# A change to a kernel

A Trainium2 kernel in raw Bass. Each change is traced through the code before it is run; then its result is given, and at the end why.

## The inputs

From the reference program:

~~~python
kernel_name = 'mk_decoder_preln_d2_seqx_r4_38a69a'
~~~

The reference program's inputs, by name, type and shape:

~~~text
x: float32 [8, 256, 256]
ctx_768: float32 [8, 256, 192]
L0_attn_Wq: float32 [4, 256, 256]
L0_attn_bq: float32 [4, 256]
L0_attn_Wk: float32 [4, 256, 256]
L0_attn_bk: float32 [4, 256]
L0_attn_Wv: float32 [4, 256, 256]
L0_attn_bv: float32 [4, 256]
L0_attn_Wo: float32 [4, 256, 256]
L0_attn_bo: float32 [4, 256]
L0_attn_W1: float32 [4, 256, 1024]
L0_attn_b1: float32 [4, 1024]
L0_attn_W2: float32 [4, 1024, 256]
L0_attn_b2: float32 [4, 256]
L0_attn_g1: float32 [4, 256]
L0_attn_be1: float32 [4, 256]
L0_attn_g2: float32 [4, 256]
L0_attn_be2: float32 [4, 256]
L0_attn_gf: float32 [256]
L0_attn_bef: float32 [256]
L0_xattn_Wv: float32 [128, 256]
L0_xattn_bv: float32 [128]
L0_xattn_Wt: float32 [128, 192]
L0_xattn_bt: float32 [128]
L0_ffn_gate_w: float32 [256, 8]
L0_ffn_w0: float32 [256, 256]
L0_ffn_b0: float32 [256]
L0_ffn_w1: float32 [256, 256]
L0_ffn_b1: float32 [256]
L1_attn_in_proj_w: float32 [1024, 256]
L1_attn_in_proj_b: float32 [1024]
L1_attn_conv_w: float32 [512, 1, 4]
L1_attn_conv_b: float32 [512]
L1_attn_x_proj_w: float32 [96, 512]
L1_attn_dt_proj_w: float32 [512, 64]
L1_attn_dt_proj_b: float32 [512]
L1_attn_out_proj_w: float32 [256, 512]
L1_attn_out_proj_b: float32 [256]
L1_attn_A_log: float32 [512, 16]
L1_attn_D: float32 [512]
L1_xattn_Wq: float32 [256, 512]
L1_xattn_Wk: float32 [192, 512]
L1_xattn_Wv: float32 [192, 512]
L1_xattn_Wo: float32 [512, 256]
L1_xattn_bo: float32 [256]
L1_ffn_Wr: float32 [256, 8]
L1_ffn_br: float32 [8]
L1_ffn_W1: float32 [8, 256, 1024]
L1_ffn_b1: float32 [8, 1024]
L1_ffn_W2: float32 [8, 1024, 256]
L1_ffn_b2: float32 [8, 256]
~~~

## The kernel

This version passes the check below. Parts that the changes do not touch are left out, as marked.

~~~python
import numpy as np
import concourse.bass as bass
from concourse import mybir
from contextlib import ExitStack
F32 = mybir.dt.float32
BF16 = mybir.dt.bfloat16
I32 = mybir.dt.int32
I16 = mybir.dt.int16
ALU = mybir.AluOpType
ACT = mybir.ActivationFunctionType
AX = mybir.AxisListType.X
P = 128
B, S, D = 8, 256, 256
N = B * S
NT = N // P
KC = D // P
PAIRS = B // 2
TT = 4
W = TT * P
L, H, HD, FF = 4, 16, 16, 1024
FM = FF // P
VA = 32
LN_EPS, ATT_EPS = 1e-5, 1e-6
HX, CT, E0 = 128, 192, 8
DI, NS, DTR, KCONV = 512, 16, 64, 4
BC = 2 * NS
IC = DI // P
NG = 2
UNITS = NS // NG * IC
QH, QD = 8, 64
QI = QH * QD
QC = QI // P
NE, EF, CAP = 8, 1024, N * 2 // 8
# ... lines 34 to 47 left out
LAST_SLOTS = (9, 12, 15, 18, 21, 24, 27, 30)
HEAD = "AAAAAAVVAAVVVVVAA"
HEAD_A, HEAD_V = HEAD.count("A"), HEAD.count("V")
LATE, LATE_X = 10, 2
C_ID, C_TRI, C_STRICT, C_ONES, C_BD = 0, 128, 256, 384, 512
# ... lines 53 to 73 left out
class Steps:
    def __init__(self, eng, sem):
        self.eng, self.sem, self.base, self.n = eng, sem, 0, 0
    def loop(self, it, per):
        self.enter()
        self.per = per
# ... lines 80 to 91 left out
    def passed(self, count):
        self.eng.wait_ge(self.sem, count)
# ... lines 94 to 118 left out
    body(PAIRS - 1, PAIRS - 2, None)
    body(None, PAIRS - 1, None)
def begun(p, q):
    if p is not None:
# ... lines 123 to 130 stand in the diff
    def __call__(self, *shape, rows=P):
        n = int(np.prod(shape))
        part = self.tile[0:rows, self.at:self.at + n]
        self.at += n
# ... lines 135 to 139 left out
def decoder(nc, t, out):
    ctx = ExitStack()
    def sem(name):
        return ctx.enter_context(nc.semaphore(name))
    ts = bass.ts
    ARENA = 51 * 1024 + 576
    arena = ctx.enter_context(nc.sbuf_tensor("arena", [P, ARENA], F32))
    keep = Arena(arena, 0)
    xst = keep(NT, D)
    hst = keep(NT, D)
    const = keep(C_ALL)
    stats, mv, ve, rstd = keep(TT, 6), keep(TT, 2), keep(TT), keep(TT)
    lgall = keep(NT, 8)
    ident, tri = const[:, C_ID:C_ID + P], const[:, C_TRI:C_TRI + P]
    strict, ones = const[:, C_STRICT:C_STRICT + P], const[:, C_ONES:C_ONES + P]
# ... lines 155 to 158 left out
    wq, wk, wv, wo = a(KC, D), a(KC, D), a(KC, D), a(KC, D)
# ... lines 160 to 180 left out
    w_in, w_xp, w_dt, w_out = a(KC, 2 * DI), a(IC, DTR + BC), a(DI), a(IC, D)
# ... lines 182 to 189 left out
    r_pair, r_r = rows2[:, 4 * D:6 * D], rows2[:, 6 * D:6 * D + NE]
# ... lines 191 to 193 left out
    last_kT, last_vv = a(QC, W), a(TT, QI)
# ... lines 195 to 203 left out
        first = 0 if p is None else PAIRS - 2
# ... lines 205 to 209 left out
    zs, xs, dt, dtx = a(IC, W), a(IC, W), a(IC, W), a(IC, W)
# ... lines 211 to 225 left out
    mx, nm, sm = a(4, 2), a(4, 2), a(TT, QH)
    pexp, pT = [a(2, S) for _ in range(2)], [a(4, P) for _ in range(2)]
    at2, at2T = a(QI), a(QC, P)
# ... lines 229 to 237 left out
    above, level = a(NT, NE, NE), a(NT, NE, NE)
    cnt, sel, top = a(NT, NE), a(NT, NE), [a(NT, NE) for _ in range(2)]
    picked, before, rank = a(NT, NE), a(NT, NE), a(NT, NE)
    lt, rk, base, over = ([a(NT) for _ in range(2)] for _ in range(4))
    tags = [a(NT, 2) for _ in range(2)]
    gate = [one[:, :, 1] for one in tags]
    gexp = a(NT)
    into = [a(NT).bitcast(I32) for _ in range(2)]
    slot_tags, slot_rows = [a(TT, 2) for _ in range(2)], [a(TT).bitcast(I32) for _ in range(2)]
    weights_at = a.at
    w1e, w2e = [a(KC, EF) for _ in range(2)], [a(EF // P, D) for _ in range(2)]
    b1e, b2e = [a(EF // P) for _ in range(2)], [a(D) for _ in range(2)]
    xg, xgT, gTe, ye = [a(TT, D) for _ in range(2)], a(KC, W), a(EF // P, W), [a(TT, D) for _ in range(2)]
    assert a.at <= ARENA, a.at
    rows_to = nc.dram_tensor("rows_to_experts", (NE * CAP, D), F32, kind="Internal").ap()
    bc_rows = nc.dram_tensor("bc_rows", (BC, W), F32, kind="Internal").ap()
    tags_to = nc.dram_tensor("tags_to_experts", (NE * CAP, 2), F32, kind="Internal").ap()
    pa = [ctx.enter_context(nc.psum_tensor(f"pa{i}", [P, 512], F32)) for i in range(4)]
    pt = [ctx.enter_context(nc.psum_tensor(f"pt{i}", [P, 512], F32)) for i in range(2)]
# ... lines 257 to 267 stand in the diff
    const_in, x_in = sem("const_in"), [sem(f"x_in{p}") for p in range(PAIRS)]
    qkv_w_in, wo_in, w1_in, w2_in = sem("qkv_w_in"), sem("wo_in"), sem("w1_in"), sem("w2_in")
    bvo_in, ln1_in, ln2_in = sem("bvo_in"), sem("ln1_in"), sem("ln2_in")
    dve_step, pool_step, act_step = sem("dve_step"), sem("pool_step"), sem("act_step")
# ... lines 272 to 289 left out
    late_done, late_out, tail_tr = sem("late_done"), sem("late_out"), sem("tail_tr")
    v2_done, v2_out = sem("v2_done"), sem("v2_out")
    proj_added = sem("proj_added")
    in_done, in_out, conv_ready, xs_ready, xp_done, xp_out = (
        sem(n) for n in ("in_done", "in_out", "conv_ready", "xs_ready", "xp_done", "xp_out"))
    dtp_done, soft_ready, dt_ready, bc_kept = (sem(n) for n in ("dtp_done", "soft_ready", "dt_ready", "bc_kept"))
    rows_in, starts_ready = [sem(f"rows_in{j}") for j in range(2)], sem("starts_ready")
    da_ready, scan_done, hc_ready, ysum_done, yg_ready, proj_done = (
        sem(n) for n in ("da_ready", "scan_done", "hc_ready", "ysum_done", "yg_ready", "proj_done"))
    s2_done, nm_ready, pexp_ready = (sem(n) for n in ("s2_done", "nm_ready", "pexp_ready"))
    pT_done, pT_out, av2_done, at2_ready, wo2_done = (sem(n) for n in ("pT_done", "pT_out", "av2_done", "at2_ready", "wo2_done"))
    route_done, wo2_out = sem("route_done"), sem("wo2_out")
# ... lines 302 to 305 left out
    logits_ready, sel_ready, rank_done, lt_ready, gexp_ready, places_ready = (
        sem(n) for n in ("logits_ready", "sel_ready", "rank_done", "lt_ready", "gexp_ready", "places_ready"))
    scattered, tr3_done, tr3_out, up3_done, gelu3_ready = (sem(n) for n in ("scattered", "tr3_done", "tr3_out", "up3_done", "gelu3_ready"))
# ... lines 309 to 325 left out
    def _(sp):
# ... lines 327 to 330 left out
        def layer_weights(l, first):
# ... lines 332 to 341 left out
            sp.dma_start(vecs[:, V_BV:V_G1, :], t["rows"][l, V_BV:V_G1].partition_broadcast(P)).then_inc(bvo_in, 16)
# ... lines 343 to 345 left out
            sp.dma_start(vecs[:, V_G1:V_B2, :], t["rows"][l, V_G1:V_B2].partition_broadcast(P)).then_inc(ln1_in, 16)
# ... lines 347 to 353 left out
            sp.dma_start(vecs[:, V_B2:, :], t["rows"][l, V_B2:].partition_broadcast(P)).then_inc(ln2_in, 16)
# ... lines 355 to 412 left out
        for one in tags:
# ... lines 414 to 420 left out
        sp.wait_ge(scattered, 16 * 2 * NT)
        for j in range(2):
            expert_rows(j, j)
        sp.wait_ge(tags_sent, 16 * 2 * NT)
# ... lines 425 to 432 left out
    def _(pool):
# ... lines 434 to 503 left out
        def send_rows(first, end, places):
# ... lines 505 to 507 left out
            for i in range(first, end):
                if places == 1:
                    pool.wait_ge(av2_done, 16 * (PAIRS - 1) + i + 5)
                for k in range(2):
                    nc.gpsimd.indirect_dma_start(
                        out=rows_to, out_offset=bass.IndirectOffsetOnAxis(ap=into[k][:, i:i + 1], axis=0), in_=hst[:, i, :], in_offset=None,
                        bounds_check=NE * CAP - 1, oob_is_err=False).then_inc(scattered, 16)
# ... lines 515 to 542 left out
        for i in range(NT):
            for k in range(2):
                nc.gpsimd.indirect_dma_start(
                    out=tags_to, out_offset=bass.IndirectOffsetOnAxis(ap=into[k][:, i:i + 1], axis=0), in_=tags[k][:, i, :], in_offset=None,
                    bounds_check=NE * CAP - 1, oob_is_err=False).then_inc(tags_sent, 16)
# ... lines 548 to 558 left out
        for j in range(2):
            pool.wait_ge(ye_added[j], 16 * TT * (NE // 2))
    @block.scalar
    def _(act):
        def layer(n, attn, ffn, end, after):
            m = n - 1
            def input_evacuated(n, k):
                act.wait_ge(ht_done, 2 * n + k + 1)
                nc.scalar.copy(hT[:, k, :], po[k][:, :]).then_inc(ht_out, 1)
# ... lines 568 to 576 left out
            if ffn:
                for s in range(2):
                    act.wait_ge(ytr_done, 2 * m + s + 1)
                    nc.scalar.copy(yT[:, :, s * S:(s + 1) * S], pt[s][:, :].rearrange("p (k t) -> p k t", k=KC)).then_inc(ytr_out, 1)
# ... lines 581 to 584 left out
            for half in range(2):
                if ffn:
                    for i in range(FM // 2 * half, FM // 2 * (half + 1)):
                        act.wait_ge(up_done, FM * m + i + 1)
                        nc.scalar.activation(gT[:, i, :], pa[(i + 2) % 4][:, :], ACT.Gelu, bias=b1[:, i:i + 1]).then_inc(gelu_ready, 1)
                if attn and half == 0:
                    for c in range(KC):
                        act.wait_ge(den_done, 2 * n + c + 1)
                        nc.scalar.activation(rden[:, c, :], pt[c][:, :], ACT.Copy, bias=ATT_EPS).then_inc(den_out, 1)
            def scores_copied(s):
# ... lines 595 to 597 left out
                for g in range(4):
                    act.wait_ge(sc_done, 4 * (BLOCKS * n + block) + g + 1)
                    nc.scalar.copy(scm[:, (4 * block + g) % SLOTS, :, :], pa[g][:, :].rearrange("p (h q) -> p h q", h=4)).then_inc(sco_ready, 1)
# ... lines 601 to 610 left out
        def last_layer_and_first_head(head):
            m = LAST - 1
            def gelu(i):
                act.wait_ge(up_done, FM * m + i + 1)
                nc.scalar.activation(gT[:, i, :], pa[(i + 2) % 4][:, :], ACT.Gelu, bias=b1[:, i:i + 1]).then_inc(gelu_ready, 1)
            act.wait_ge(r1_ready, 2 * LAST)
            head(2)
            for s in range(2):
                act.wait_ge(ytr_done, 2 * m + s + 1)
                nc.scalar.copy(yT[:, :, s * S:(s + 1) * S], po[s][:, :].rearrange("p (k t) -> p k t", k=KC)).then_inc(ytr_out, 1)
# ... lines 621 to 641 left out
        def mixer(p, q, n, head_alone=False):
# ... lines 643 to 689 left out
            def x_half(c):
                act.wait_ge(in_done, 8 * n + c + 1)
                a_(xpad[:, c, :, 3:3 + S], x_banks[c][:, :].rearrange("p (s t) -> p s t", s=2), ACT.Identity,
                   bias=in_b[:, c:c + 1]).then_inc(in_out, 1)
            def z_half(c):
                act.wait_ge(in_done, 8 * n + IC + c + 1)
                a_(zs[:, c, :], z_banks[c][:, :], ACT.Silu, bias=in_b[:, IC + c:IC + c + 1]).then_inc(in_out, 1)
# ... lines 697 to 699 left out
            def late(k, dst, bank):
                act.wait_ge(late_done, LATE * tails + LATE_X * ends + k + 1)
# ... lines 702 to 704 left out
                nc.scalar.copy(dst, bank).then_inc(late_out, 1)
# ... lines 706 to 728 left out
            drain = 2 if at.lone else 0
            def value_out(m):
                act.wait_ge(v2_done, TT * q + m + 1)
                nc.scalar.copy(vv[:, m, :], value_banks[m][:, :]).then_inc(v2_out, 1)
            def last_out(k):
                if k < QC:
                    late(k, last_kT[:, k, :], bank_head)
                else:
                    act.wait_ge(v2_done, TT * p + k - QC + 1)
                    nc.scalar.copy(last_vv[:, k - QC, :], bank_head[:, :]).then_inc(v2_out, 1)
            def cross(i):
                if i % 2 == 0 and 1 <= i // 2 <= 16:
                    u = i // 2 - 1
                    tile, h0 = u // 4, 4 * (u % 4 // 2) + u % 2
# ... lines 743 to 751 left out
                if i % 2 == 1 and 0 <= (i - 3 - drain) // 2 < 16:
# ... lines 753 to 756 left out
                    nc.scalar.copy(pT[u % 2], at.tr[u % 2][:, :].rearrange("p (b i) -> p b i", b=4)).then_inc(pT_out, 1)
                if i % 8 == 3 + drain and i >= 11:
                    act.wait_ge(at2T_done, 4 * q + (i - 11 - drain) // 8 + 1)
                    nc.scalar.copy(at2T, at.rows[:, :].rearrange("p (k t) -> p k t", k=QC)).then_inc(at2T_out, 1)
            if p is not None:
                step.at(ACT_STEPS * p + 2)
                for i in range(UNITS):
# ... lines 764 to 771 left out
                    if n is None and i - 2 in LAST_SLOTS:
                        last_out(LAST_SLOTS.index(i - 2))
                    if n is not None:
                        head(i)
            elif n is None:
                for i in range(CROSS_SLOTS):
                    cross(i)
                    if i == 8:
                        top_gates(0, NT - TT, 1)
# ... lines 781 to 791 left out
            if n is not None:
                x_half(1)
                x_half(2)
                if p is not None:
# ... lines 796 to 801 stand in the diff
                conv_silu(1)
                conv_silu(2)
                if p is not None:
                    act.wait_ge(yg_ready, IC * p + IC)
# ... lines 806 to 808 left out
                nc.scalar.copy(dtr_bc, xp_bank[0:DTR + BC, :]).then_inc(xp_out, 1)
# ... lines 810 to 815 left out
                for half in halves:
                    a_(soft_e[:, half], soft_e[:, half], ACT.Exp, scale=-1.0).then_inc(soft_e_ready, 1)
# ... lines 818 to 821 left out
                for s in range(2):
                    late(s, xrT[:, :, s * S:(s + 1) * S], route_banks[s])
            if n is not None:
                for k, half in enumerate(halves):
# ... lines 826 to 833 stand in the diff
                    late(routed + 4 + s, xnT[:, :, s * S:(s + 1) * S], late_banks[s])
            if n is not None:
                step.at(ACT_STEPS * n)
                decay_value(0, decay_steps(0, decay_exp(0, n), n))
# ... lines 838 to 840 left out
            if n is None:
                for s in range(2):
                    late((LATE if p is not None else 0) + s, xrT[:, :, s * S:(s + 1) * S], route_banks[s])
        last_layer_and_first_head(mixer(None, None, 0, True))
        ssm_and_cross(act, mixer)
        top_gates(NT - TT, NT, 2)
        with act.Fori(0, NE // 2) as q:
            for j in range(2):
                for s in range(2):
                    act.wait_ge(tr3_done, 4 * q + 2 * j + s + 1)
                    nc.scalar.copy(xgT[:, :, s * S:(s + 1) * S], pt[s][:, :].rearrange("p (k t) -> p k t", k=KC)).then_inc(tr3_out, 1)
                act.wait_ge(we_in[j], 64 * q + 64)
                for m in range(EF // P):
                    act.wait_ge(up3_done, 16 * q + 8 * j + m + 1)
                    a_(gTe[:, m, :], pa[m % 4][:, :], ACT.Gelu, bias=b1e[j][:, m:m + 1]).then_inc(gelu3_ready, 1)
    @block.vector
    def _(dve):
# ... lines 858 to 894 left out
        def end_added(pair, group):
            dve.wait_ge(rstd_ready, group)
            rows, old = hst[:, ts(pair, TT), :], xst[:, ts(pair, TT), :]
# ... lines 898 to 903 left out
        def layer(n, attn, ffn, end, after, head=None):
# ... lines 905 to 920 left out
            def capped(j):
                dve.wait_ge(qk_done, 4 * n + j + 1)
                v.tensor_scalar(expq[:, j, :], pa[(j + 2) % 4][:, :], qkb[:, j:j + 1], 0.0, ALU.add, ALU.min).then_inc(min_ready, 1)
# ... lines 924 to 975 left out
            def mask_scores(tile):
# ... lines 977 to 979 left out
                for g in range(4):
                    dve.wait_ge(sc_done, 4 * (BLOCKS * n + block) + g + 1)
                    v.tensor_tensor(scm[:, (4 * block + g) % SLOTS, :, :], pa[g][:, :].rearrange("p (h q) -> p h q", h=4),
                                    tri.unsqueeze(1).broadcast_to([P, 4, P]), ALU.mult).then_inc(scm_ready, 1)
# ... lines 984 to 987 left out
            def ffn_residual(s):
                dve.wait_ge(down_done, 2 * m + s + 1)
                dve.wait_ge(yb_ready, 2 * m + s + 1)
                v.tensor_tensor(two(r1, s), po[s][:, :].rearrange("p (t d) -> p t d", t=2), two(yb, s), ALU.add).then_inc(down_out, 1)
# ... lines 992 to 1041 left out
        def compared(first, end):
            n = end - first
            lg = lgall[:, first:end, :]
            one, other = lg.unsqueeze(2).broadcast_to([P, n, NE, NE]), lg.unsqueeze(3).broadcast_to([P, n, NE, NE])
            mask = const[:, C_LOWER:C_LOWER + NE * NE].rearrange("p (e f) -> p e f", e=NE).unsqueeze(1).broadcast_to([P, n, NE, NE])
# ... lines 1047 to 1055 left out
        def chosen(first, end):
# ... lines 1057 to 1060 left out
            for k in range(2):
                step.after(v.tensor_tensor(picked[:, at], top[k][:, at], lgall[:, at], ALU.mult))
                step.after(v.tensor_reduce(lt[k][:, at], picked[:, at], AX, ALU.add))
            v.tensor_tensor(gexp[:, at], lt[1][:, at], lt[0][:, at], ALU.subtract).then_inc(lt_ready, 1)
            slots = slot0.unsqueeze(1).broadcast_to([P, end - first, NE])
            for k in range(2):
                step.after(v.tensor_tensor(picked[:, at], top[k][:, at], slots, ALU.mult))
# ... lines 1068 to 1074 stand in the diff
                step.after(v.tensor_tensor(before[:, i, :], total[:, i - 1, :], before[:, i - 1, :], ALU.add))
            at = slice(first, end)
            step.after(v.tensor_tensor(rank[:, at], pa[0][:, 0:NT * NE].rearrange("p (t e) -> p t e", t=NT)[:, at], before[:, at], ALU.add))
        def placed(first, end):
            at = slice(first, end)
            for k in range(2):
                step.after(v.tensor_tensor(picked[:, at], top[k][:, at], rank[:, at], ALU.mult))
                step.after(v.tensor_reduce(rk[k][:, at], picked[:, at], AX, ALU.add))
                step.after(v.tensor_scalar(over[k][:, at], rk[k][:, at], float(CAP), float(NE * CAP), ALU.is_ge, ALU.mult))
# ... lines 1084 to 1087 left out
        def weighed(first, end, ready):
            at = slice(first, end)
            dve.wait_ge(gexp_ready, ready)
            dve.wait_ge(tokens_in, 32)
# ... lines 1092 to 1099 stand in the diff
                counted(0, NT - TT)
            if i == 4:
                chosen(0, NT - TT)
            if i == 6:
                ranked(0, NT - TT, 1)
            if i == 8:
                placed(0, NT - TT)
            if i == 10:
                weighed(0, NT - TT, 1)
        def mixer(p, q, n, head_alone=False):
# ... lines 1110 to 1120 left out
            drain = 2 if at.lone else 0
            def wide(r, n):
                return r.unsqueeze(1).broadcast_to([P, n, r.shape[1]])
            def rows_of(pair):
                return [xst[:, bass.ds(pair * TT + i, 1), :].rearrange("p a d -> p (a d)") for i in range(TT)]
# ... lines 1126 to 1140 left out
            def inverse(count, norm):
                dve.wait_ge(head_a, HEAD_A * n + count)
# ... lines 1143 to 1152 left out
            def gate_logits():
                gates = part(10)[:, 0:TT * E0].rearrange("p (t e) -> p t e", t=TT)
                step.after(v.tensor_reduce(gmax, gates, AX, ALU.max))
                v.tensor_tensor(lg, gates, gmax.unsqueeze(2).broadcast_to([P, TT, E0]), ALU.subtract).then_inc(head_v, 1)
# ... lines 1157 to 1215 left out
            def cross(i):
                if i % 2 == 0 and i // 2 < 16:
                    u = i // 2
                    dve.wait_ge(s2_done, 16 * q + u + 1)
                    step.after(v.tensor_reduce(mx[:, u % 4, :], at.score[u % 2][:, :].rearrange("p (b j) -> p b j", b=2), AX, ALU.max))
                    v.tensor_scalar(nm[:, u % 4, :], mx[:, u % 4, :], -SCALE, None, ALU.mult).then_inc(nm_ready, 1)
                if i % 8 == 0 and i >= 8:
# ... lines 1223 to 1229 stand in the diff
                    row_of = xst[:, bass.ds(q * TT + tile, 1), :].rearrange("p a d -> p (a d)")
                    dve.wait_ge(wo2_done, 4 * q + tile + 1)
                    if tile == 0:
                        dve.wait_ge(xc_ready, q + 1)
                    v.tensor_tensor(row_of, at.out[:, 0:D], row_of, ALU.add).then_inc(wo2_out, 1)
            def drive(i):
# ... lines 1236 to 1240 left out
                v.tensor_tensor(uh[i % len(uh)], dtx[:, c, :].unsqueeze(1).broadcast_to([P, NG, W]), Bs[g % 2], ALU.mult).then_inc(u_ready, 1)
# ... lines 1242 to 1256 left out
            def convolved(c):
                dve.wait_ge(in_out, 8 * n + c + 1)
# ... lines 1259 to 1269 left out
            def step_sizes():
                halves = [slice(0, IC // 2), slice(IC // 2, IC)]
                for k, half in enumerate(halves):
                    dve.wait_ge(soft_e_ready, 2 * n + k + 1)
                    v.tensor_scalar(soft_d[:, half], soft_e[:, half], 1.0, None, ALU.add).then_inc(soft_u_ready, 1)
# ... lines 1275 to 1280 left out
                for k, half in enumerate(halves):
                    dve.wait_ge(soft_ready, 2 * n + k + 1)
                    step.after(v.scalar_tensor_tensor(soft_l[:, half], soft_d[:, half], 1.0, soft_l[:, half], ALU.is_gt, ALU.mult))
                    v.tensor_tensor(dt[:, half], dt[:, half], soft_l[:, half], ALU.add).then_inc(dt_ready, 1)
                    dve.wait_ge(dt_ready, 2 * n + k + 1)
                    v.tensor_tensor(dtx[:, half], dt[:, half], xs[:, half], ALU.mult).then_inc(dtx_ready, 1)
# ... lines 1287 to 1298 left out
            if p is not None:
                for c in range(IC):
                    dve.wait_ge(ysum_done, UNITS * p + UNITS - IC + c + 1)
                    step.after(v.scalar_tensor_tensor(dtx[:, c, :], xs[:, c, :], skip[:, c:c + 1], pa[c][:, :], ALU.mult, ALU.add))
                    v.tensor_tensor(dtx[:, c, :], dtx[:, c, :], zs[:, c, :], ALU.mult).then_inc(yg_ready, 1)
# ... lines 1304 to 1310 left out
                    end_statistics(PAIRS - 1)
                    end_added(PAIRS - 1, GROUPS + 3)
            if p is not None:
                rows, pair = rows_of(p), xst[:, ts(p, TT), :]
# ... lines 1315 to 1321 stand in the diff
                statistics(rows)
            if q is not None:
                cross(UNITS + 3 + drain)
                dve.wait_ge(wo2_out, 4 * q + 4)
                step.apart(v.tensor_tensor(xst[:, ts(q, TT), :], xst[:, ts(q, TT), :], wide(r_xo, TT), ALU.add))
            if p is not None:
                if q is not None:
                    dve.wait_ge(tail_tr, p)
                scaled(tail_group + 1, rows, xnt).then_inc(xn_ready, 1)
# ... lines 1331 to 1333 left out
                for c in range(IC):
                    dve.wait_ge(abs_ready, IC * n + c + 1)
                    v.tensor_scalar(dt[:, c, :], dt_banks[c][:, :], dt_b[:, c:c + 1], 0.0, ALU.add, ALU.max).then_inc(relu_ready, 1)
            if q is not None:
# ... lines 1338 to 1347 stand in the diff
            assert step.n == want, (step.n, want)
        layer(LAST, None, (L - 1, PAIRS - 1), PAIRS - 2, None, mixer(None, None, 0, True))
        step.at(L * PAIRS * (ATTN_STEPS + FFN_STEPS) + (PAIRS - 1) * END_STEPS)
        dve.wait_ge(h_ready, LAYERS_DONE)
# ... lines 1352 to 1354 left out
        dve.wait_ge(logits_ready, PAIRS)
        compared(NT - TT, NT)
        counted(NT - TT, NT)
        chosen(NT - TT, NT)
        ranked(NT - TT, NT, 2)
        placed(NT - TT, NT)
        weighed(NT - TT, NT, 2)
        def experts_out(q, first):
            for j in range(2):
# ... lines 1364 to 1366 left out
                def evicted(s):
                    dve.wait_ge(down3_done[j], 2 * q + s + 1)
                    v.tensor_tensor(two(ye[j], s), po[s][:, :].rearrange("p (t d) -> p t d", t=2),
                                    b2e[j].unsqueeze(1).broadcast_to([P, 2, D]), ALU.add).then_inc(down3_out[j], 1)
# ... lines 1371 to 1392 left out
    def _(pe):
        mm = nc.tensor.matmul
# ... lines 1395 to 1397 left out
        def layer(n, attn, ffn, end, after):
# ... lines 1399 to 1416 left out
            def weigh(block):
                s, part = block // 3, block % 3
                keys_of, half_of = 2 * s + part // 2, (part + 1) // 2
                for c in range(KC):
                    for odd in range(2):
                        for j in range(4):
# ... lines 1423 to 1428 left out
                            last = mm(pt[s][ts(j, VA), c * S + half_of * P:c * S + (half_of + 1) * P], vpad[:, keys_of, at:at + VA],
                                      scm[:, (4 * block + j) % SLOTS, 2 * c + odd, :], start=part == 0 and c == 0 and odd == 0, stop=True,
                                      skip_group_check=True, tile_position=(0, VA * j))
                last.then_inc(av_done, 1)
            def denominators():
                pe.wait_ge(reach_ready, n + 1)
                for c in range(KC):
                    mm(pt[c][:, :], head_block, reach[:, c, :], start=True, stop=True).then_inc(den_done, 1)
# ... lines 1437 to 1549 left out
        def last_layer_and_first_head(head):
# ... lines 1551 to 1568 left out
            for s in range(2):
                pe.wait_ge(y_ready, 2 * m + s + 1)
                for k in range(KC):
                    for i in range(2):
                        last = transposed(po[s][:, ts(2 * k + i, P)], y[:, 2 * s + i, ts(k, P)])
# ... lines 1574 to 1599 left out
            head(23)
            head(24)
        flat_sel = sel.rearrange("p t e -> p (t e)")
        def ranks(first, end, ready):
# ... lines 1604 to 1610 stand in the diff
            turns = (bank_head,) if p is not None else pt
            tT, vT, tsq, vsq, tn, eb = similarity_tiles(p)
            at = cross_banks(p, n)
            ahead = 1 if at.lone else 0
            def part(u):
                free = HEAD[:max(u - len(turns) + 1, 0)]
                if "A" in free:
                    pe.wait_ge(head_a, HEAD_A * n + free.count("A"))
                if "V" in free:
                    pe.wait_ge(head_v, HEAD_V * n + free.count("V"))
                return turns[u % len(turns)][:, :]
            def text():
                bank = part(0)
                pe.wait_ge(ctxn_in, 32 * n + 32)
                mm(bank, w_st[:, 0, :], ctxN, start=True, stop=False)
                mm(bank, w_st[DTR:P, 1, :], ctxN_more, start=False, stop=True).then_inc(head_done, 1)
            def text_norm():
                bank = part(1)
                pe.wait_ge(head_a, HEAD_A * n + 1)
                mm(bank, ones, tsq, start=True, stop=True).then_inc(head_done, 1)
# ... lines 1631 to 1698 left out
            def state_sum(i):
                g, c = i // IC, i % IC
                pe.wait_ge(hc_ready, UNITS * p + i + 1)
                for n in range(NG):
                    last = mm(pa[c][:, :], ident, uh[i % len(uh)][:, n, :], start=g == 0 and n == 0, stop=g == NS // NG - 1 and n == NG - 1)
                last.then_inc(ysum_done, 1)
            def scores2(u, banks=at.score, keys=last_kT if at.lone else kT):
                tile, j, e = u // 4, u % 4 // 2, u % 2
                if u > ahead:
                    pe.wait_ge(pexp_ready, 16 * q + u - ahead)
                if not at.lone and u >= 6 and u % 4 == 2:
                    pe.wait_ge(wo2_out, 4 * q + u // 4)
                for b in range(2):
                    last = mm(banks[u % 2][:, b * S:(b + 1) * S], qT[ts(e, QD), 2 * j + b, ts(tile, P)],
                              keys[ts(e, QD), 2 * j + b, (tile // 2) * S:(tile // 2 + 1) * S], start=True, stop=True)
                last.then_inc(s2_done, 1)
            def weights_transposed(u):
                pe.wait_ge(pexp_ready, 16 * q + u + 1)
                if u > ahead:
                    pe.wait_ge(pT_out, 16 * q + u - ahead)
                if not at.lone and u >= 5 and u % 4 == 1:
                    pe.wait_ge(at2T_out, 4 * q + u // 4)
                if at.lone and u == 0:
                    pe.wait_ge(v2_out, TT * q + TT)
                if not at.lone and u in (2, 3):
                    pe.wait_ge(v2_out, TT * q + u + 1)
                for b in range(2):
                    for k in range(2):
                        last = transposed(at.tr[u % 2][:, ts(2 * b + k, P)], pexp[u % 2][:, b, ts(k, P)])
                last.then_inc(pT_done, 1)
            def weigh2(u):
                tile, h0 = u // 4, 4 * (u % 4 // 2) + u % 2
# ... lines 1731 to 1741 stand in the diff
            def late_bank(k):
                if k >= 4:
                    pe.wait_ge(late_out, late_base + routed + k - 3)
                return late_banks[k % 4][:, :]
            def keys(m, bank=None):
                if bank is None:
                    bank = late_bank(m)
                mm(bank, w_k[:, 0, ts(m, P)], ctxT[:, 0, :], start=True, stop=False)
                mm(bank, w_k[0:CT - P, 1, ts(m, P)], ctxT[0:CT - P, 1, :], start=False, stop=True).then_inc(late_done, 1)
            def values(m, bank=None):
                if bank is None:
                    bank = value_banks[m][:, :]
                    if m == 1:
                        pe.wait_ge(v2_out, TT * q + 1)
                mm(bank, ctxT[:, 0, ts(m, P)], w_v[:, 0, :], start=True, stop=False)
                mm(bank, ctxT[0:CT - P, 1, ts(m, P)], w_v[0:CT - P, 1, :], start=False, stop=True).then_inc(v2_done, 1)
# ... lines 1758 to 1764 left out
            def queries(m):
                bank = late_bank(6 + m)
                pe.wait_ge(late_out, late_base + routed + 6)
                for c in range(KC):
                    last = mm(bank, w_q[:, c, ts(m, P)], xnT[:, c, :], start=c == 0, stop=c == KC - 1)
                last.then_inc(late_done, 1)
            def last_step(k):
# ... lines 1772 to 1775 left out
                elif k <= QC:
                    pe.wait_ge(late_out, late_base + k)
                else:
                    pe.wait_ge(v2_out, TT * p + k - QC)
                if k < QC:
                    keys(k, bank)
                else:
                    values(k - QC, bank)
# ... lines 1784 to 1789 stand in the diff
                if i < 2 and not at.lone:
                    values(i)
                if i % 2 == 1 and i // 2 < 16:
# ... lines 1793 to 1795 left out
                if i in (4, 6) and not at.lone:
                    values(i // 2)
                if i % 8 == 2 and i >= 10:
                    tile = i // 8 - 1
                    pe.wait_ge(at2_ready, 4 * q + tile + 1)
                    if at.lone:
# ... lines 1802 to 1804 left out
                    for c in range(QC):
                        last = transposed(at.rows[:, ts(c, P)], at2[:, ts(c, P)])
                    last.then_inc(at2T_done, 1)
                if i % 8 == 3 + 2 * ahead and i >= 11 + 2 * ahead:
                    tile = i // 8 - 1
                    pe.wait_ge(at2T_out, 4 * q + tile + 1)
                    if not at.lone:
                        pe.wait_ge(pexp_ready, 16 * q + min(4 * tile + 6, 16))
                    for c in range(QC):
                        last = mm(at.out[:, 0:D], at2T[:, c, :], w_o[:, c, :], start=c == 0, stop=c == QC - 1)
# ... lines 1815 to 1818 left out
            for i in range(UNITS + 1):
# ... lines 1820 to 1827 left out
                elif p is not None and i in LAST_SLOTS:
                    last_step(LAST_SLOTS.index(i))
            if n is not None:
                for c in range(1, IC):
# ... lines 1832 to 1846 stand in the diff
                            last = mm(proj_banks[s][:, ts(i, D)], dtx[:, c, ts(2 * s + i, P)], w_out[:, c, :], start=c == 0, stop=c == IC - 1)
                    last.then_inc(proj_done, 1)
# ... lines 1849 to 1854 stand in the diff
                pe.wait_ge(in_out, 8 * n + 3)
                for c in range(IC):
                    pe.wait_ge(xs_ready, IC * n + c + 1)
                    last = mm(xp_bank[0:DTR + BC, :], w_xp[:, c, :], xs[:, c, :], start=c == 0, stop=c == IC - 1)
                last.then_inc(xp_done, 1)
                pe.wait_ge(in_out, 8 * n + 4)
                in_half(IC + 1, z_banks[1])
                pe.wait_ge(xp_out, n + 1)
                for c in range(IC):
                    if c == 0 and p is not None:
                        pe.wait_ge(proj_added, 2 * p + 1)
                    if c == 1:
                        pe.wait_ge(in_out, 8 * n + 5)
                    if c == 3:
                        pe.wait_ge(in_out, 8 * n + 6)
                    mm(dt_banks[c][:, :], w_dt[:, ts(c, P)], dtr, start=True, stop=True).then_inc(dtp_done, 1)
            if p is not None:
                pe.wait_ge(proj_added, 2 * p + 2)
# ... lines 1873 to 1887 left out
            def router(copied):
                pe.wait_ge(late_out, copied)
                for i in range(TT):
                    for c in range(KC):
                        last = mm(route_bank[:, ts(i, NE)], xrT[:, c, ts(i, P)], w_r[:, c, :], start=c == 0, stop=c == KC - 1)
                last.then_inc(route_done, 1)
            if n is not None and q is not None:
                rows_routed()
            if p is not None:
                if n is not None:
                    pe.wait_ge(w_cross_in, CROSS_W_IN)
                    pe.wait_ge(ctx_in, 32 * p + 32)
                    for m in range(4):
                        if m >= 2:
                            pe.wait_ge(in_out, 8 * n + 5 + m)
                        keys(m)
                for s in range(2):
                    tail_transposed(s)
                pe.sem_inc(tail_tr, 1)
            if n is not None and q is not None:
# ... lines 1908 to 1922 stand in the diff
            if p is not None:
                pe.wait_ge(late_out, late_base + LATE + (LATE_X if q is not None else 0))
        last_layer_and_first_head(mixer(None, None, 0, True))
        ssm_and_cross(pe, mixer)
        ranks(NT - TT, NT, 2)
        def experts(q, first):
            for j in range(2):
                pe.wait_ge(xg_in[j], 16 * q + 16)
                for s in range(2):
                    if j:
                        pe.wait_ge(tr3_out, 4 * q + s + 1)
                    for c in range(KC):
                        for i in range(2):
                            last = transposed(pt[s][:, ts(2 * c + i, P)], xg[j][:, 2 * s + i, ts(c, P)])
# ... lines 1937 to 1939 left out
                for m in range(EF // P):
                    if m >= 4:
                        pe.wait_ge(gelu3_ready, 16 * q + 8 * j + m - 3)
                    for c in range(KC):
                        last = mm(pa[m % 4][:, :], w1e[j][:, c, ts(m, P)], xgT[:, c, :], start=c == 0, stop=c == KC - 1)
# ... lines 1945 to 1958 left out
def host_arrays(inputs):
    f = {k: np.asarray(a) for k, a in inputs.items()}
    c = np.ascontiguousarray
    rows = [f["L0_attn_" + n] for n in ("bv", "bo", "g1", "be1", "b2", "g2", "be2")]
# ... lines 1963 to 2005 left out
~~~

## The check

Each version is built for the chip and then run in the instruction-level simulator with its race detector on. The run must end, and the outputs must be finite and agree with the reference within bounds. A version can fail by a data race, a semaphore race, a deadlock, NaN or inf, wrong values, a read of memory that it has not written, or a refusal by the build. The simulator fills memory that was never written with NaN and refuses most reads of bytes that still belong to an earlier tile.

## Change 1, to the kernel above

~~~diff
--- before.py
+++ after.py
@@ -123,8 +123,8 @@
         return p + 1, p, 0 if q is None else q
     return (0, 0, 0) if q is None else (PAIRS, PAIRS, q)
 class CrossBanks:
-    def __init__(self, lone, score, tr, out):
-        self.lone, self.score, self.tr, self.rows, self.out = lone, score, tr, out[0], out[1]
+    def __init__(self, lone, score, tr, out, av):
+        self.lone, self.score, self.tr, self.rows, self.out, self.av = lone, score, tr, out[0], out[1], av
 class Arena:
     def __init__(self, tile, at):
         self.tile, self.at, self.top = tile, at, at
@@ -257,11 +257,11 @@
     po = [ctx.enter_context(nc.psum_tensor(f"po{i}", [P, 512], F32)) for i in range(2)]
     bank_head, bank_score, bank_tr, bank_av = pt[0], pt[1], po[0], po[1]
     x_banks, z_banks = (pt[0], pa[0], pa[1], pa[2]), (pa[0], pa[2], pt[0], pt[1])
-    proj_banks, xp_bank = (pa[3], pt[0]), pa[1]
+    proj_banks, last_proj_banks, xp_bank = (pa[3], pt[0]), (pa[0], pt[0]), pa[1]
     def cross_banks(p, n):
         if p is None and n is None:
-            return CrossBanks(True, lone_score, lone_tr, (lone_out, lone_out))
-        return CrossBanks(False, (bank_score, bank_score), (bank_tr, bank_tr), (bank_tr, bank_score))
+            return CrossBanks(True, lone_score, lone_tr, (lone_out, lone_out), (bank_av, pa[1]))
+        return CrossBanks(False, (bank_score, bank_score), (bank_tr, bank_tr), (bank_tr, bank_score), (bank_av, bank_av))
     value_banks, route_banks, route_bank = (po[1], po[1], po[0], po[0]), (pa[2], pa[3]), pa[2]
     lone_score, lone_tr, lone_out = (pt[1], pt[0]), (po[0], pa[3]), pa[2]
     dt_banks, late_banks = (pa[3], pa[0], pa[1], pa[2]), (po[0], po[1], pt[0], pt[1])
@@ -796,6 +796,8 @@
                     act.wait_ge(ysum_done, UNITS * p + UNITS)
                 x_half(3)
                 conv_silu(0)
+            if p is not None and n is None:
+                last_out(len(LAST_SLOTS) - 1)
             if crossing:
                 cross(UNITS + 3)
             if n is not None:
@@ -826,8 +828,6 @@
                     act.wait_ge(soft_u_ready, 2 * n + k + 1)
                     a_(soft_l[:, half], soft_d[:, half], ACT.Ln).then_inc(soft_ready, 1)
             if p is not None:
-                if n is None:
-                    last_out(len(LAST_SLOTS) - 1)
                 for k in range(4) if n is not None else ():
                     late(routed + k, kT[:, k, :], late_banks[k])
                 for s in range(2):
@@ -1068,7 +1068,7 @@
                 step.after(v.tensor_reduce(base[k][:, at], picked[:, at], AX, ALU.add))
         def ranked(first, end, ready):
             dve.wait_ge(rank_done, ready)
-            total = pa[1][:, 0:NT * NE].rearrange("p (t e) -> p t e", t=NT)
+            total = pa[0][:, NT * NE:2 * NT * NE].rearrange("p (t e) -> p t e", t=NT)
             if first == 0:
                 step.after(v.memset(before[:, 0, :], 0.0))
             for i in range(max(first, 1), end):
@@ -1092,8 +1092,13 @@
             step.after(v.tensor_scalar(gate[0][:, at], gexp[:, at], 1.0, None, ALU.add))
             step.after(v.reciprocal(gate[0][:, at], gate[0][:, at]))
             v.tensor_tensor(gate[1][:, at], gate[0][:, at], gexp[:, at], ALU.mult).then_inc(tags_ready, 1)
+        def logits_kept(pair):
+            dve.wait_ge(route_done, pair + 1)
+            v.tensor_tensor(lgall[:, ts(pair, TT), :], route_bank[:, 0:TT * NE].rearrange("p (t e) -> p t e", t=TT),
+                            r_r.unsqueeze(1).broadcast_to([P, TT, NE]), ALU.add).then_inc(logits_ready, 1)
         def early_routing(i):
             if i == 0:
+                logits_kept(PAIRS - 2)
                 dve.wait_ge(logits_ready, PAIRS - 1)
                 compared(0, NT - TT)
             if i == 2:
@@ -1223,7 +1228,7 @@
                     tile = i // 8 - 1
                     dve.wait_ge(av2_done, 16 * q + 4 * tile + 4)
                     step.after(v.reciprocal(sm[:, tile, :], sm[:, tile, :]))
-                    v.tensor_tensor(at2.rearrange("p (h d) -> p h d", h=QH), bank_av[:, :].rearrange("p (h d) -> p h d", h=QH),
+                    v.tensor_tensor(at2.rearrange("p (h d) -> p h d", h=QH), at.av[tile % 2][:, :].rearrange("p (h d) -> p h d", h=QH),
                                     sm[:, tile, :].unsqueeze(2).broadcast_to([P, QH, QD]), ALU.mult).then_inc(at2_ready, 1)
                 if i % 8 == 3 + drain and i >= 11 + drain:
                     tile = (i - 11 - drain) // 8
@@ -1315,7 +1320,7 @@
                 for s in range(2):
                     half = xst[:, bass.ds(p * TT + 2 * s, 2), :]
                     dve.wait_ge(proj_done, 2 * p + s + 1)
-                    v.tensor_tensor(half, proj_banks[s][:, :].rearrange("p (t d) -> p t d", t=2), half, ALU.add).then_inc(proj_added, 1)
+                    v.tensor_tensor(half, (proj_banks if n is not None else last_proj_banks)[s][:, :].rearrange("p (t d) -> p t d", t=2), half, ALU.add).then_inc(proj_added, 1)
                 dve.wait_ge(proj_added, 2 * p + 2)
                 v.tensor_tensor(pair, pair, wide(r_out, TT), ALU.add).then_inc(xc_ready, 1)
                 hold(dve, xc_ready, p + 1)
@@ -1338,10 +1343,8 @@
                 scaled(cross_group + 1, rows_of(q), [xr[:, i, :] for i in range(TT)]).then_inc(xr_ready, 1)
             if n is not None:
                 step_sizes()
-            if q is not None:
-                dve.wait_ge(route_done, q + 1)
-                v.tensor_tensor(lgall[:, ts(q, TT), :], route_bank[:, 0:TT * NE].rearrange("p (t e) -> p t e", t=TT), wide(r_r, TT), ALU.add)\
-                    .then_inc(logits_ready, 1)
+            if q is not None and (n is not None or p is None):
+                logits_kept(q)
             want = (HEAD_STEPS - (HEAD_ALONE if first else 0) if n is not None else 0) + (TAIL_STEPS if p is not None else 0) + (CROSS_STEPS if q is not None else 0)
             want += END_STEPS if first else 0
             want += ROUTED_EARLY if p is None and n is None else 0
@@ -1604,7 +1607,10 @@
             pe.wait_ge(sel_ready, ready)
             at = slice(first * NE, end * NE)
             mm(pa[0][:, at], strict, flat_sel[:, at], start=True, stop=True)
-            mm(pa[1][:, at], ones, flat_sel[:, at], start=True, stop=True).then_inc(rank_done, 1)
+            mm(pa[0][:, NT * NE + first * NE:NT * NE + end * NE], ones, flat_sel[:, at], start=True, stop=True).then_inc(rank_done, 1)
+        def kept_busy(bank, count):
+            for _ in range(count):
+                mm(bank[:, :], ident, last_kT[:, 0, :], start=True, stop=True)
         def mixer(p, q, n, head_alone=False):
             heads, tails, ends = begun(p, q)
             late_base = LATE * tails + LATE_X * ends
@@ -1731,11 +1737,11 @@
                 pe.wait_ge(pT_out, 16 * q + u + 1)
                 if u == 0:
                     pe.wait_ge(v2_out, TT * q + 2)
-                if u % 4 == 0 and tile:
-                    pe.wait_ge(at2_ready, 4 * q + tile)
+                if u % 4 == 0 and tile > ahead:
+                    pe.wait_ge(at2_ready, 4 * q + tile - ahead)
                 for b in range(2):
                     for k in range(2):
-                        last = mm(bank_av[:, ts(h0 + 2 * b, QD)], pT[u % 2][:, 2 * b + k, :],
+                        last = mm(at.av[tile % 2][:, ts(h0 + 2 * b, QD)], pT[u % 2][:, 2 * b + k, :],
                                   (last_vv if at.lone else vv)[:, 2 * (tile // 2) + k, ts(h0 + 2 * b, QD)], start=k == 0, stop=k == 1)
                 last.then_inc(av2_done, 1)
             routed = LATE_X if q is not None and n is not None else 0
@@ -1784,6 +1790,8 @@
             def cross_scores(i):
                 if at.lone and i == 6:
                     ranks(0, NT - TT, 1)
+                if at.lone and i == 10:
+                    pe.wait_ge(logits_ready, q)
                 if i % 2 == 0 and i // 2 + ahead < 16:
                     scores2(i // 2 + ahead)
             def cross(i):
@@ -1832,15 +1840,25 @@
                     if p is not None:
                         pe.wait_ge(yg_ready, IC * p + c)
                     in_half(c, x_banks[c])
+            if p is not None and n is None:
+                for c in range(IC):
+                    pe.wait_ge(yg_ready, IC * p + c + 1)
+                    if c == 0:
+                        pe.wait_ge(v2_out, TT * p + TT)
+                    for s in range(2):
+                        for i in range(2):
+                            last = mm(last_proj_banks[s][:, ts(i, D)], dtx[:, c, ts(2 * s + i, P)], w_out[:, c, :], start=c == 0 and i == 0, stop=c == IC - 1,
+                                      skip_group_check=True)
+                        if c == IC - 1:
+                            last.then_inc(proj_done, 1)
+            if at.lone:
+                kept_busy(pa[0], 1)
             if q is not None:
                 cross(UNITS + 1)
                 cross(UNITS + 2)
-            if p is not None:
+            if p is not None and n is not None:
                 pe.wait_ge(yg_ready, IC * p + IC)
-                if n is not None:
-                    pe.wait_ge(in_out, 8 * n + 1)
-                else:
-                    pe.wait_ge(v2_out, TT * p + TT)
+                pe.wait_ge(in_out, 8 * n + 1)
                 for s in range(2):
                     for i in range(2):
                         for c in range(IC):
@@ -1849,6 +1867,12 @@
             if q is not None:
                 for i in range(UNITS + 3, UNITS + 4 + 2 * ahead):
                     cross(i)
+            if at.lone:
+                pe.wait_ge(at2_ready, 4 * q + TT)
+                kept_busy(po[1], 6)
+            if p is not None and n is None:
+                pe.wait_ge(late_out, late_base + QC)
+                kept_busy(pa[1], 7)
             if n is not None:
                 pe.wait_ge(in_out, 8 * n + 2)
                 in_half(IC, z_banks[0])
@@ -1908,15 +1932,15 @@
                 router(late_base + routed)
             if p is not None:
                 for m in range(4):
+                    if n is None and m == 3:
+                        pe.wait_ge(late_out, late_base + LATE - 2)
+                        scores2(0, lone_score, last_kT)
                     queries(m)
-                if n is None:
-                    pe.wait_ge(late_out, late_base + LATE - 2)
-                    scores2(0, lone_score, last_kT)
             if n is None:
                 rows_routed()
                 router(late_base + (LATE if p is not None else 0) + LATE_X)
             if p is not None:
-                if q is not None:
+                if q is not None and n is not None:
                     pe.wait_ge(logits_ready, q + 1)
             if n is not None:
                 pe.wait_ge(in_out, 8 * n + 8)
~~~

### Trace

1. Hunks in order.
 - `CrossBanks` gains `av`. `last_proj_banks = (pa[0], pt[0])` is new. Lone `av` is `(bank_av, pa[1])`, that is po[1] and pa[1].
 - ACT `last_out(7)` moves ahead of `cross(UNITS + 3)`.
 - DVE `ranked` reads `total` from pa[0] columns 128..255, formerly pa[1] columns 0..127.
 - `logits_kept` is split out, and pair 2 is handled in `early_routing(0)`.
 - DVE reads `at.av[tile % 2]` and `last_proj_banks`.
 - PE `ranks` writes the ones product into pa[0]. `kept_busy` is new.
 - PE `weigh2` uses the `av` pair. `cross_scores` waits on `logits_ready`.
 - The last projection moves and is reordered.
 - `kept_busy` calls write pa[0], po[1] and pa[1].
 - `scores2(0, lone_score, last_kT)` moves before `queries(3)`. The final `logits_ready` wait is narrowed.

2. `last_out(7)`. It waits `v2_done >= TT*p + 4` and copies bank_head (pt[0]) to `last_vv[:, 3]`. PE issues the values at slot 30 in `last_step(7)`, before any projection. The new projection waits `v2_out >= TT*p + 4` at c=0 before it writes pt[0]. ACT's copy needs nothing from that projection, so there is neither a cycle nor an overwrite.

3. Last projection, p=3, n=None. Each c waits `yg_ready >= 12 + c + 1`. DVE's `yg_ready` c comes after its read of pa[c], so pa[0] is free once 13 is met.
 - Does `start=c == 0 and i == 0` damage the i=1 columns? The i=0 matmul clears the bank's bits and sets columns 0..255. The i=1, c=0 matmul finds its bits clear and overwrites, and c=1..3 add. This is the first-matmul-only idiom in the Trainium skill's PSUM page.
 - pa[0] held the state sum, and its bits were cleared by the i=0 matmul. `proj_done` rises once per s, after c=3, with s=0 first. DVE waits `2*p + s + 1` and reads the same banks. Closed.

4. `kept_busy(pa[1], 7)` with p=3, n=None. It waits `late_out >= late_base + 4`, so all four last_kT chunks are written, chunk 0 among them. pa[1]'s DVE reader finished by the `yg_ready` wait for c=1. The later readers of route_bank use pa[2]. Closed.

5. The moved `scores2(0, ...)` writes lone_score[0] = pt[1]. It uses qT chunks 0 and 1. With routed = 0, late indices 6 and 7 are queries 0 and 1, and `late_out >= late_base + 8` means both are out. Query 1 used late_banks[7 % 4] = pt[1], which has been copied. queries(3) uses late_banks[9 % 4] = po[1]. The banks are disjoint.

6. `logits_kept(2)` moved to the lone mixer. pa[2] holds pair 2's logits until DVE reads them in `early_routing(0)`.
 - Who writes pa[2] first in the lone mixer? `at.rows` and `at.out` are both pa[2]. The rows are written from i=10, and `cross_scores(10)` carries `pe.wait_ge(logits_ready, q)` with q=3. Pair 2's increment brings the count to 3.
 - The call order of `cross_scores` and `cross` is in lines left out. DVE's `at2_ready` for tile 0, awaited before the rows, also follows `early_routing(0)`. Pair 2 therefore has its logits read first.
 - PE's `ranks(0, 12, 1)` at i=6 waits `sel_ready`, which DVE gives only after `compared` and `counted`. No cycle appears.

7. The `av` pair. `weigh2(u)` at tile 2 waits `at2_ready >= 4*q + 1`, tile 0's read of po[1]. Tile 3 waits for tile 1's read of pa[1]. Tile 1 is the first use of pa[1], whose previous accesses are PE writes. For non-lone, ahead=0 gives the old condition. Closed.

8. Moved ranks, layout by hand. NT*NE = 128.
 - Early `ranks(0, 12, 1)`: strict product to pa[0][0:96], ones product to pa[0][128:224]. Both are single matmuls; the second start clears bits but not data, so columns 0..95 stay.
 - Late `ranks(12, 16, 2)`: pa[0][96:128] and pa[0][224:256].
 - Early `ranked(0, 12, 1)` reads total[0..10] for before[1..11], and rank columns 0..95.
 - Late `ranked(12, 16, 2)` starts with i = max(12, 1) = 12, and `before[:, i, :]` is `total[:, i - 1, :]` plus `before[:, i - 1, :]`. It reads total[:, 11, :], which is pa[0] columns 128 + 88 = 216 to 223.
 - Those eight columns come only from the early ones product. They must survive in PSUM from slot 6 of the lone mixer until after it.

9. Does anything write pa[0] in between? `if at.lone: kept_busy(pa[0], 1)` stands after the loop `for i in range(UNITS + 1)` and before `cross(UNITS + 1)`.
 - Its body is `mm(bank[:, :], ident, last_kT[:, 0, :], start=True, stop=True)`. The output is all 512 columns and the moving operand is W = 512 wide, so it overwrites columns 216..223 with keys of the last pair.
 - The early ranks are at i == 6 on the same PE queue, so they precede it. `ranks(12, 16, 2)` follows `ssm_and_cross(pe, mixer)` and does not rewrite 216..223.
 - Matmuls start and complete in program order, so this holds on every schedule.

10. Is that overwrite also a race? DVE's early pa[0] reads at slot 6 precede its later max and at2 work, on which PE's later `pexp_ready` and `at2_ready` waits depend. The write is therefore ordered after the early reads. The late DVE read waits `rank_done` 2, which PE raises after it. Every access is ordered, so the damage is silent.

11. Consequence. total[11] should hold per-expert counts of token tile 11, averaging 128*2/8 = 32. Instead, finite per-partition key values are added. before[12..15] lose the right count, so the ranks of tokens in tiles 12..15 are shifted onto slots taken by tile 11 and its neighbours, and differ by partition. `placed` turns them into scatter rows. Two tokens then share one slot, one row's data is lost, and the expert contribution of many tokens goes missing or goes to the wrong token. The values stay finite.

12. `kept_busy(po[1], 6)` waits `at2_ready >= 4*q + 4`, so po[1]'s last DVE read is over. The expert matmuls that reuse it are on the same PE queue. Closed.

13. Weighing. The moved projection, the av pair and the logits move are covered by waits. The certain fault is the full-bank pa[0] write between the early totals and the late read of total[11]. It is ordered, finite and met on every schedule. The forecast is wrong values, with a small chance that the misplaced slots surface in another form.

Verdict before the run: it gives wrong values (chance of passing: 4 in 100).

### Result

The version failed with a data race.

~~~text
RaceCondition: Single-core race (core 0)
WRITE(rows_to_experts) without proper synchronization with prior op WRITE(rows_to_experts) that updates scattered to 336, but this WRITE only waited on scattered >= 0. Both are SDMA packets (numbered per (queue, engine) ring, over the whole run, in the order their producers registered them): prior is packet #20 on SWDGE queue 0 (qPoolDynamic) engine 3; current is packet #24 on SWDGE queue 0 (qPoolDynamic) engine 0: different SDMA engines of one queue, and nothing but a waited semaphore orders packets across engines. Remedy: wait the earlier DMA's semaphore before issuing the later one, or keep [cut]
Prior Instruction I-1073 :  PL DMACopy out=[dt.float32@rows_to_experts_set:[[256, 4096], [1, 256]]] in=[dt.float32@arena_set+6656:[[52800, 128], [1, 256]], dt.int32@arena_set+20561:[[52800, 128], [1, 1]], R[Pool_val_4095_1071]] queue=qPoolDynamic mode=Copy oob_is_err=False cce_op=AluOpType.bypass single_packet=False ant_dge_precooked=False  update:S[scattered]+=16
Current Instruction I-1098 :  PL DMACopy out=[dt.float32@rows_to_experts_set:[[256, 4096], [1, 256]]] in=[dt.float32@arena_set+7168:[[52800, 128], [1, 256]], dt.int32@arena_set+20563:[[52800, 128], [1, 1]], R[Pool_val_4095_1096]] queue=qPoolDynamic mode=Copy oob_is_err=False cce_op=AluOpType.bypass single_packet=False ant_dge_precooked=False  update:S[scattered]+=16
~~~

## Trying a fix

Step 9 found it: `kept_busy(pa[0], 1)` overwrites total[11]. The message shows its effect: prior packet #20 (`scattered` to 336, 21 times 16) scatters tile 10, current packet #24 tile 12, the first misranked one. The repair here spares columns 0..255; other banks look busy there.

~~~diff
--- before.py
+++ after.py
@@ -1609,7 +1609,7 @@
             mm(pa[0][:, at], strict, flat_sel[:, at], start=True, stop=True)
             mm(pa[0][:, NT * NE + first * NE:NT * NE + end * NE], ones, flat_sel[:, at], start=True, stop=True).then_inc(rank_done, 1)
-        def kept_busy(bank, count):
+        def kept_busy(bank, count, at=0):
             for _ in range(count):
-                mm(bank[:, :], ident, last_kT[:, 0, :], start=True, stop=True)
+                mm(bank[:, at:W], ident, last_kT[:, 0, at:W], start=True, stop=True)
         def mixer(p, q, n, head_alone=False):
             heads, tails, ends = begun(p, q)
@@ -1853,5 +1853,5 @@
                             last.then_inc(proj_done, 1)
             if at.lone:
-                kept_busy(pa[0], 1)
+                kept_busy(pa[0], 2, 2 * NT * NE)
             if q is not None:
                 cross(UNITS + 1)
~~~

The filler now writes only columns 256..511 of pa[0], so total[11] at 216..223 reaches the late `ranked` and no two tokens share a slot. `start=True` clears bits, not data, and the late ranks also start afresh. No semaphore count changes. The remaining risk is a fault in another moved part that the early stop of the run hid; the waits traced for those parts make it small. Chance of passing: 89 in 100.

The patched version passed the check.

The pass confirms that sparing pa[0] columns 0..255 cures the fault; the patched version was not run on a chip. It adds no wait and keeps the 512 streamed columns, as two matmuls of 256. The cause's "other banks look busy there" is false of po[1]: tile 3 uses pa[1], and PE's slot 26 wait, `at2_ready` for tile 2, already follows the last earlier read of po[1], so it was another place to mend.

## Why change 1 failed

The scatters wait for nothing between each other, so in the passing kernel distinct row indices alone, built from each expert's base and the token's rank, keep their rows apart. That nothing but a waited semaphore orders packets across engines comes from the message, and the Trainium skill's DMA page agrees. A chip would be harmed too: the totals are overwritten there as well, and where two rows collide on one slot, data is lost (not run).

The trace in hindsight. Steps 8, 9 and 11 hold and reached the fault. The forecast failed on the form. Step 10 asked about a race only on pa[0] and ended with "the damage is silent"; step 13 put wrong values first and left a small chance of another form. Neither step checked whether shared slots show before the outputs are compared.

The printed lines of `send_rows` answer that. `out=rows_to` is addressed through `into[k][:, i:i + 1]`, and each transfer does `.then_inc(scattered, 16)`. The one wait printed inside the loop, on `av2_done`, orders no scatter after another. The printed wait on the semaphore, `sp.wait_ge(scattered, 16 * 2 * NT)`, comes after all of them. Their safety rests on distinct indices, and step 11 had just taken that away. Two unordered writes to one DRAM row are a data race, met before any output is compared.

To carry over. When a change corrupts indices that feed several unordered indirect scatters into one DRAM tensor, check whether rows can now coincide between transfers: the fault then appears as a data race before it appears as wrong values.
